# A change to a kernel

A Trainium2 kernel in Tile for eight cores. Each change is traced through the code before it is run; then its result is given, and at the end why.

## The inputs

From the reference program:

~~~python
kernel_name = 'mk_adaln_d1_jaxref_r8_f73b33'
~~~

The reference program's inputs, by name, type and shape, before any split over the cores:

~~~text
L0_attn_x: bfloat16 [16, 256, 256]
L0_attn_g_norm: bfloat16 [256]
L0_attn_Wq: bfloat16 [256, 2048]
L0_attn_Wkv: bfloat16 [256, 256]
L0_attn_Wout: bfloat16 [2048, 256]
L0_attn_g_out: bfloat16 [256]
L0_ffn_W_up: bfloat16 [256, 256]
L0_ffn_W_down: bfloat16 [256, 256]
L0_ffn_W_gate: bfloat16 [8, 256]
L0_ffn_W_expert: bfloat16 [256, 256]
L0_c: bfloat16 [16, 256]
L0_wmod: bfloat16 [256, 1536]
~~~

## The kernel

This version passes the check below.

~~~python
import concourse.bass as bass
import concourse.tile as tile
from concourse import mybir
from concourse.masks import make_identity
from concourse.libnrt import PhysicalAddress, logical_to_physical_core_id
from concourse.replica_groups import get_dma_mask_from_physical
F32 = mybir.dt.float32
BF = mybir.dt.bfloat16
AF = mybir.ActivationFunctionType
OP = mybir.AluOpType
H = 16
EPS = 1e-5
def input_shard_spec():
    m = ("core_a", "core_b", "hbm")
    return {"L0_attn_x": (m, None, None), "L0_c": (m, None)}
def kernel(tc, ins, outs):
    nc = tc.nc
    out = outs[0]
    x = ins["L0_attn_x"]
    c = ins["L0_c"]
    wmod = ins["L0_wmod"]
    g_norm = ins["L0_attn_g_norm"]
    g_out = ins["L0_attn_g_out"]
    Wq = ins["L0_attn_Wq"]
    Wkv = ins["L0_attn_Wkv"]
    Wout = ins["L0_attn_Wout"]
    Wup = ins["L0_ffn_W_up"]
    Wdn = ins["L0_ffn_W_down"]
    Wg = ins["L0_ffn_W_gate"]
    We = ins["L0_ffn_W_expert"]
    V, S, G, T = nc.vector, nc.scalar, nc.gpsimd, nc.tensor
    from contextlib import ExitStack
    PEONLY = {mybir.EngineType.PE}
    with ExitStack() as es:
        es.enter_context(nc.allow_low_precision("bf16 operands with fp32 accumulation"))
        cp = es.enter_context(tc.tile_pool(name="consts", bufs=1))
        wk = es.enter_context(tc.tile_pool(name="work", bufs=2))
        ps_s = es.enter_context(tc.psum_pool(name="ps_s", bufs=3))
        ps_o = es.enter_context(tc.psum_pool(name="ps_o", bufs=2))
        ps_a = es.enter_context(tc.psum_pool(name="ps_a", bufs=2))
        ps_w = es.enter_context(tc.psum_pool(name="ps_w", bufs=1))
        x_sb = cp.tile([128, 4, 256], BF, name="x_sb")
        xr = x.rearrange("b (p t) d -> p b t d", p=128)
        cT = cp.tile([128, 2, 2], BF, name="cT")
        wm = cp.tile([128, 2, 1536], BF, name="wm")
        wmr = wmod.rearrange("(k p) n -> p k n", p=128)
        gn = cp.tile([128, 2], BF, name="gn")
        wq = cp.tile([128, 2, 2048], BF, name="wq")
        wqr = Wq.rearrange("(k p) n -> p k n", p=128)
        wkv = cp.tile([128, 2, 256], BF, name="wkv")
        wo = cp.tile([128, H, 256], BF, name="wo")
        wup = cp.tile([128, 2, 256], BF, name="wup")
        wdn = cp.tile([128, 2, 256], BF, name="wdn")
        we = cp.tile([128, 2, 256], BF, name="we")
        wg = cp.tile([8, 256], BF, name="wg")
        go1 = cp.tile([1, 256], BF, name="go1")
        gob = cp.tile([128, 256], BF, name="gob")
        D = nc.sync
        for k in range(2):
            D.dma_start(out=cT[:, k, :], in_=c[:, k * 128 : (k + 1) * 128].rearrange("b p -> p b"))
        S.dma_start(out=wm[:, :, 0:512], in_=wmr[:, :, 0:512])
        S.preload_act_table_set("natural_log_exp_and_others")
        D.dma_start(out=x_sb[:, 0:2, :], in_=xr[:, 0])
        D.dma_start(out=x_sb[:, 2:4, :], in_=xr[:, 1])
        G.dma_start(out=go1[:], in_=g_out[:].unsqueeze(0))
        G.dma_start(out=gn[:], in_=g_norm.rearrange("(k p) -> p k", p=128))
        D.dma_start(out=wkv[:], in_=Wkv.rearrange("(k p) n -> p k n", p=128))
        D.dma_start(out=wq[:, :, 0:1024], in_=wqr[:, :, 0:1024])
        D.dma_start(out=wm[:, :, 512:1536], in_=wmr[:, :, 512:1536])
        D.dma_start(out=wq[:, :, 1024:2048], in_=wqr[:, :, 1024:2048])
        D.dma_start(out=wup[:], in_=Wup.rearrange("(k p) n -> p k n", p=128))
        D.dma_start(out=wdn[:], in_=Wdn.rearrange("(k p) n -> p k n", p=128))
        D.dma_start(out=we[:], in_=We.rearrange("(k p) n -> p k n", p=128))
        D.dma_start(out=wg[:], in_=Wg[:, :])
        D.dma_start(out=wo[:], in_=Wout.rearrange("(h p) n -> p h n", p=128))
        ones = cp.tile([128, 128], BF, name="ones")
        V.memset(ones[:], 1.0)
        ident = cp.tile([128, 128], BF, name="ident")
        make_identity(nc, ident[:])
        G.partition_broadcast(gob[:], go1[:], channels=128)
        eps_t = cp.tile([128, 1], F32, name="eps_t")
        V.memset(eps_t[:], EPS)
        epsq_t = cp.tile([128, 1], F32, name="epsq_t")
        V.memset(epsq_t[:], 1e-12 / 256.0)
        epsk_t = cp.tile([128, 1], F32, name="epsk_t")
        V.memset(epsk_t[:], 1e-12)
        v_sb = cp.tile([128, 4, 129], BF, name="v_sb")
        V.memset(v_sb[:, :, 128:129], 1.0)
        ec = cp.tile([128, 4], F32, name="ec")
        S.activation(ec[:], cT[:].rearrange("p k b -> p (k b)"), AF.Exp, scale=-1.0)
        V.tensor_scalar(ec[:], ec[:], 1.0, None, OP.add)
        rc = cp.tile([128, 4], F32, name="rc")
        V.reciprocal(rc[:], ec[:])
        sf = cp.tile([128, 4], F32, name="sf")
        V.tensor_mul(sf[:], cT[:].rearrange("p k b -> p (k b)"), rc[:])
        sTb = cp.tile([128, 2, 4, 128], BF, name="sTb")
        for b in range(2):
            V.tensor_copy(sTb[:, 0, b::2, :], sf[:, b::2].unsqueeze(2).to_broadcast([128, 2, 128]))
        def mod_bcast(pool, tag, lo, n, b, parts):
            p = pool.tile([128, 512], F32, name="pm", tag=tag)
            for u in range(parts):
                for k in range(2):
                    T.matmul(p[:, 0:n], lhsT=sTb[:, u, k * 2 + b, :], rhs=wm[:, k, lo : lo + n], start=(u == 0 and k == 0), stop=(u == parts - 1 and k == 1))
            return p
        warm = ps_s.tile([128, 512], F32, name="warm", tag="s")
        for i in range(60):
            T.matmul(warm[:, 0:128], lhsT=ones[:], rhs=ones[:], start=True, stop=True)
        pmod = [mod_bcast(ps_o, "o", 0, 512, b, 1) for b in range(2)]
        def rstd_of(var_ap, n, name):
            l = wk.tile([128, n], F32, name=name + "l", tag=name + "l")
            S.activation(l[:], var_ap, AF.Ln, bias=eps_t[:])
            r = wk.tile([128, n], F32, name=name + "r", tag=name + "r")
            S.activation(r[:], l[:], AF.Exp, scale=-0.5)
            return r
        def stats(src_list, name):
            n = len(src_list)
            mv = wk.tile([128, n, 2], F32, name=name + "mv", tag=name + "mv")
            for i, s in enumerate(src_list):
                st = wk.tile([128, 6], F32, name=name + "st", tag=name + "st", bufs=4)
                V.bn_stats(st[:], s)
                V.bn_aggr(mv[:, i, :], st[:])
            return mv, rstd_of(mv[:, :, 1], n, name)
        xnT = cp.tile([128, 2, 512], BF, name="xnT")
        kT = cp.tile([128, 4, 128], BF, name="kT")
        qs = cp.tile([128, 2, H, 256], BF, name="qs")
        qh = cp.tile([128, 2, H, 256], BF, name="qh")
        gnf = cp.tile([128, 2], F32, name="gnf")
        zt = {}
        def ln1(b):
            ts = [2 * b, 2 * b + 1]
            mv, rs = stats([x_sb[:, t, :] for t in ts], "ln1")
            for i, t in enumerate(ts):
                z = wk.tile([128, 256], F32, name="z", tag="z", bufs=4)
                V.tensor_scalar(z[:], x_sb[:, t, :], mv[:, i, 0:1], rs[:, i : i + 1], OP.subtract, OP.mult)
                zt[t] = z
        def front_v(b):
            ts = [2 * b, 2 * b + 1]
            hs = []
            for i, t in enumerate(ts):
                t1 = wk.tile([128, 256], F32, name="t1", tag="t1", bufs=4)
                V.scalar_tensor_tensor(t1[:], pmod[b][:, 256:512], 1.0, zt[t][:], OP.add, OP.mult)
                h1 = wk.tile([128, 256], F32, name="h1", tag="h1", bufs=4)
                V.tensor_add(h1[:], pmod[b][:, 0:256], t1[:])
                hs.append(h1)
            mv2, rs2 = stats([h[:] for h in hs], "ln2")
            xns = []
            for i, t in enumerate(ts):
                xn = wk.tile([128, 256], BF, name="xn", tag="xn", bufs=4)
                V.tensor_scalar(xn[:], hs[i][:], mv2[:, i, 0:1], rs2[:, i : i + 1], OP.subtract, OP.mult)
                xns.append(xn)
            return xns
        def front_t(b, xns):
            pt = ps_a.tile([128, 2, 256], BF, name="pt", tag="a")
            for i in range(2):
                for k in range(2):
                    T.transpose(pt[:, k, i * 128 : (i + 1) * 128], xns[i][:, k * 128 : (k + 1) * 128], ident[:])
            S.activation(xnT[:, 0, b * 256 : (b + 1) * 256], pt[:, 0, :], AF.Copy, scale=gnf[:, 0:1])
            V.tensor_scalar(xnT[:, 1, b * 256 : (b + 1) * 256], pt[:, 1, :], gnf[:, 1:2], None, OP.mult)
        khs = {}
        def kv_proj(b):
            p = ps_o.tile([128, 2, 256], F32, name="pkv", tag="o")
            kss = wk.tile([128, 2], F32, name="kss", tag="kss")
            for i in range(2):
                t = 2 * b + i
                for k in range(2):
                    T.matmul(p[:, i, :], lhsT=xnT[:, k, t * 128 : (t + 1) * 128], rhs=wkv[:, k, :], start=(k == 0), stop=(k == 1))
                junk = wk.tile([128, 128], BF, name="junk", tag="junk")
                S.activation(junk[:], p[:, i, 0:128], AF.Square, accum_out=kss[:, i : i + 1])
            V.tensor_copy(v_sb[:, 2 * b : 2 * b + 2, 0:128], p[:, :, 128:256])
            kl = wk.tile([128, 2], F32, name="kl", tag="kl")
            S.activation(kl[:], kss[:], AF.Ln, bias=epsk_t[:])
            kr = wk.tile([128, 2], F32, name="kr", tag="kr")
            S.activation(kr[:], kl[:], AF.Exp, scale=-0.5)
            for i in range(2):
                kh = wk.tile([128, 128], BF, name="kh", tag="kh")
                V.tensor_scalar(kh[:], p[:, i, 0:128], kr[:, i : i + 1], None, OP.mult)
                khs[2 * b + i] = kh
        def k_tr(b):
            ptk = ps_o.tile([128, 2, 128], BF, name="ptk", tag="o")
            for i in range(2):
                T.transpose(ptk[:, i, :], khs[2 * b + i][:], ident[:])
            V.tensor_copy(kT[:, 2 * b : 2 * b + 2, :], ptk[:])
        q2s = {}
        def qproj(b, p_):
            p = ps_a.tile([128, 2, 256], F32, name="pq", tag="a")
            for i in range(2):
                h = 2 * p_ + i
                for k in range(2):
                    T.matmul(p[:, i, :], lhsT=wq[:, k, h * 128 : (h + 1) * 128], rhs=xnT[:, k, b * 256 : (b + 1) * 256], start=(k == 0), stop=(k == 1))
            S.copy(qs[:, b, 2 * p_ : 2 * p_ + 2, :], p[:])
            q2 = wk.tile([128, 2, 256], BF, name="q2", tag="q2", bufs=8)
            V.tensor_mul(q2[:], qs[:, b, 2 * p_ : 2 * p_ + 2, :], qs[:, b, 2 * p_ : 2 * p_ + 2, :])
            q2s[b, p_] = q2
        def qnorm(b, g):
            pn = ps_a.tile([128, 2, 256], F32, name="pn", tag="a")
            for j in range(4):
                T.matmul(pn[32 * j : 32 * j + 32, :, :], lhsT=ones[:, 0:32], rhs=q2s[b, g * 4 + j][:], start=True, stop=True, tile_position=(0, 32 * j))
            ln_n = wk.tile([128, 2, 256], F32, name="ln_n", tag="ln_n")
            S.activation(ln_n[:], pn[:], AF.Ln, bias=epsq_t[:])
            rn = wk.tile([128, 2, 256], BF, name="rn", tag="rn")
            S.activation(rn[:], ln_n[:], AF.Exp, scale=-0.5)
            for j in range(4):
                rnb = wk.tile([128, 2, 256], BF, name="rnb", tag="rnb", bufs=4)
                G.partition_broadcast(rnb[:], rn[32 * j : 32 * j + 1, :, :], channels=128)
                hsl = slice(g * 8 + 2 * j, g * 8 + 2 * j + 2)
                V.tensor_mul(qh[:, b, hsl, :], qs[:, b, hsl, :], rnb[:])
        gate = cp.tile([128, 2, 2, 256], F32, name="gate")
        gag = cp.tile([128, 2, 256], F32, name="gag")
        fm = cp.tile([128, 4, 2], F32, name="fm")
        sT = cp.tile([128, 4], BF, name="sT")
        wupT = cp.tile([128, 2, 256], BF, name="wupT")
        wdnR = cp.tile([128, 2, 256], BF, name="wdnR")
        wdnT = cp.tile([128, 2, 2, 256], BF, name="wdnT")
        weg = cp.tile([128, 2, 2, 264], BF, name="weg")
        def late_lo():
            V.tensor_sub(sTb[:, 1], sf[:].unsqueeze(2).to_broadcast([128, 4, 128]), sTb[:, 0])
            V.tensor_copy(sT[:], sf[:])
        def late_gate(b, i):
            p = mod_bcast(ps_s, "s", (512, 1280)[i], 256, b, 2)
            ab = wk.tile([128, 256], F32, name="ab", tag="ab")
            S.activation(ab[:], p[:, 0:256], AF.Abs)
            G.tensor_scalar(ab[:], ab[:], 0.25, None, OP.max)
            sg = wk.tile([128, 256], F32, name="sg", tag="sg")
            V.tensor_scalar(sg[:], p[:, 0:256], 0.0, 2.0, OP.is_ge, OP.mult)
            G.tensor_scalar(sg[:], sg[:], -1.0, None, OP.add)
            G.tensor_mul(gate[:, i, b, :], sg[:], ab[:])
            if i == 0:
                G.tensor_mul(gag[:, b, :], gate[:, 0, b, :], gob[:])
        def late_rest():
            pf = ps_s.tile([128, 4, 2], F32, name="pf", tag="s")
            for j in range(4):
                for k in range(2):
                    T.matmul(pf[:, j, :], lhsT=wm[:, k, 768 + j * 128 : 896 + j * 128], rhs=sT[:, 2 * k : 2 * k + 2], start=(k == 0), stop=(k == 1))
            V.tensor_copy(fm[:, 0:2, :], pf[:, 0:2, :])
            V.tensor_scalar(fm[:, 2:4, :], pf[:, 2:4, :], 1.0, None, OP.add)
            for src, dst in ((wup, wupT), (wdn, wdnR)):
                pw = ps_s.tile([128, 2, 256], BF, name="pw", tag="s")
                for dk in range(2):
                    for ok in range(2):
                        T.transpose(pw[:, dk, ok * 128 : (ok + 1) * 128], src[:, ok, dk * 128 : (dk + 1) * 128], ident[:])
                S.copy(dst[:], pw[:])
            pg = ps_s.tile([128, 2, 8], BF, name="pg", tag="s")
            for k in range(2):
                T.transpose(pg[:, k, :], wg[:, k * 128 : (k + 1) * 128], ident[0:8, 0:8])
            for b in range(2):
                V.tensor_copy(weg[:, b, :, 256:264], pg[:])
                for k in range(2):
                    G.tensor_mul(wdnT[:, b, k, :], wdnR[:, k, :], gate[:, 1, b, :])
                    G.tensor_mul(weg[:, b, k, 0:256], we[:, k, :], gate[:, 1, b, :])
        mine = cp.tile([128, 4, 256], BF, name="mine")
        every = cp.tile([128, 8, 4, 256], BF, name="every")
        rden = cp.tile([128, 32, 2], F32, name="rden")
        ov = out.rearrange("(r b) (p t) d -> p r b t d", b=2, p=128)
        units = [(b, t, p) for b in range(2) for t in range(2) for p in range(8)]
        As, os_, pts, oTs, pws = {}, {}, {}, {}, {}
        def sim(u):
            b, t, p = units[u]
            ps = ps_s.tile([128, 2, 2, 128], F32, name="ps", tag="s")
            A = wk.tile([128, 2, 2, 128], BF, name="A", tag="A", bufs=3)
            for kc in range(2):
                T.matmul(ps[:, kc, :, :], lhsT=kT[:, b * 2 + kc, :], rhs=qh[:, b, 2 * p : 2 * p + 2, t * 128 : (t + 1) * 128], start=True, stop=True)
            S.activation(A[:], ps[:], AF.Exp, scale=16.0)
            As[u] = A
        def av(u):
            b, t, p = units[u]
            po = ps_o.tile([128, 2, 256], F32, name="po", tag="o")
            for i in range(2):
                for kc in range(2):
                    T.matmul(po[:, i, 0:129], lhsT=As[u][:, kc, i, :], rhs=v_sb[:, b * 2 + kc, :], start=(kc == 0), stop=(kc == 1))
            V.reciprocal(rden[:, u, :], po[:, :, 128])
            o = wk.tile([128, 2, 128], BF, name="o", tag="o", bufs=4)
            V.tensor_mul(o[:], po[:, :, 0:128], rden[:, u, :].unsqueeze(2).to_broadcast([128, 2, 128]))
            os_[u] = o
        def otr(u):
            if u % 2 == 0:
                pts[u // 2] = ps_a.tile([128, 4, 128], BF, name="po2", tag="a")
            pt = pts[u // 2]
            for i in range(2):
                T.transpose(pt[:, (u % 2) * 2 + i, :], os_[u][:, i, :], ident[:])
            if u % 2 == 1:
                oT = wk.tile([128, 4, 128], BF, name="oT", tag="oT", bufs=4)
                S.copy(oT[:], pt[:])
                oTs[u // 2] = oT
        def wout(u2):
            b, t, p = units[2 * u2]
            if p == 0:
                pws[2 * b + t] = ps_w.tile([128, 256], F32, name="pwo", tag="w")
            pw = pws[2 * b + t]
            for i in range(4):
                h = 2 * p + i
                T.matmul(pw[:], lhsT=oTs[u2][:, i, :], rhs=wo[:, h, :], start=(h == 0), stop=(h == H - 1))
        st_ = {}
        def ffn_ln(t):
            b = t // 2
            pw = pws[t]
            mv, rs = stats([pw[:]], "ln3")
            t2 = wk.tile([128, 256], F32, name="t2", tag="t2")
            V.scalar_tensor_tensor(t2[:], pw[:], mv[:, 0, 0:1], gag[:, b, :], OP.subtract, OP.mult)
            x1 = wk.tile([128, 256], F32, name="x1", tag="x1", bufs=4)
            V.scalar_tensor_tensor(x1[:], t2[:], rs[:], x_sb[:, t, :], OP.mult, OP.add)
            mv, rs = stats([x1[:]], "ln4")
            y = wk.tile([128, 256], BF, name="y", tag="y")
            V.tensor_scalar(y[:], x1[:], mv[:, 0, 0:1], rs[:], OP.subtract, OP.mult)
            st_[t] = (x1, y)
        def ffn_tr(t):
            b = t // 2
            x1, y = st_[t]
            pt = ps_a.tile([128, 2, 128], BF, name="pt2", tag="a")
            for k in range(2):
                T.transpose(pt[:, k, :], y[:, k * 128 : (k + 1) * 128], ident[:])
            hT = wk.tile([128, 2, 128], BF, name="hT", tag="hT")
            S.activation(hT[:, 0, :], pt[:, 0, :], AF.Identity, scale=fm[:, 2, b : b + 1], bias=fm[:, 0, b : b + 1])
            V.tensor_scalar(hT[:, 1, :], pt[:, 1, :], fm[:, 3, b : b + 1], fm[:, 1, b : b + 1], OP.mult, OP.add)
            st_[t] = (x1, hT)
        def ffn_up(t):
            b = t // 2
            x1, hT = st_[t]
            pu = ps_a.tile([128, 2, 128], F32, name="pu", tag="a")
            for ok in range(2):
                for k in range(2):
                    T.matmul(pu[:, ok, :], lhsT=wupT[:, k, ok * 128 : (ok + 1) * 128], rhs=hT[:, k, :], start=(k == 0), stop=(k == 1))
            uT = wk.tile([128, 2, 128], BF, name="uT", tag="uT")
            S.activation(uT[:], pu[:], AF.Relu)
            pe = ps_a.tile([128, 264], F32, name="pe", tag="a")
            for k in range(2):
                T.matmul(pe[:], lhsT=hT[:, k, :], rhs=weg[:, b, k, :], start=(k == 0), stop=(k == 1))
            m8 = wk.tile([128, 8], F32, name="m8", tag="m8")
            V.max(m8[:], pe[:, 256:264])
            nm = wk.tile([128, 1], F32, name="nm", tag="nm")
            V.tensor_scalar(nm[:], m8[:, 0:1], -1.0, None, OP.mult)
            e2 = wk.tile([128, 2], F32, name="e2", tag="e2")
            es_ = wk.tile([128, 1], F32, name="es_", tag="es_")
            S.activation(e2[:], m8[:, 0:2], AF.Exp, bias=nm[:], accum_out=es_[:])
            er = wk.tile([128, 1], F32, name="er", tag="er")
            V.reciprocal(er[:], es_[:])
            sw = wk.tile([128, 1], F32, name="sw", tag="sw")
            V.tensor_mul(sw[:], es_[:], er[:])
            t3 = wk.tile([128, 256], F32, name="t3", tag="t3")
            V.scalar_tensor_tensor(t3[:], pe[:, 0:256], sw[:], x1[:], OP.mult, OP.add)
            st_[t] = (t3, uT)
        def ffn_dn(t):
            b = t // 2
            t3, uT = st_[t]
            pdn = ps_a.tile([128, 256], F32, name="pdn", tag="a")
            for ok in range(2):
                T.matmul(pdn[:], lhsT=uT[:, ok, :], rhs=wdnT[:, b, ok, :], start=(ok == 0), stop=(ok == 1))
            V.tensor_add(mine[:, t, :], pdn[:], t3[:])
        def send(cc):
            for arm in tc.SwitchCoreId([mybir.EngineType.Pool, mybir.EngineType.SP], n=128):
                r = arm.logical % 8
                dst = logical_to_physical_core_id(arm.logical - r, arm.node_id_4)
                pa = PhysicalAddress.from_phys(dst, node_id=arm.node_id_4)
                mask = get_dma_mask_from_physical(int(arm) % 128, dst)
                for t in range(4):
                    if r != 0:
                        cc.remote_dma(every[:, r, t, :], mine[:, t, :], remote_sem=cc.sems[t], pid=pa.pnc, routing_id=pa.rid, dma_engine_mask=mask)
                    else:
                        nc.sync.dma_start(out=ov[:, 0, t // 2, t % 2], in_=mine[:, t, :])
                        if t == 0:
                            cc.wait_entry_barrier(synchronizes=[every[:]])
                        n = 0
                        for q in range(1, 8):
                            src = logical_to_physical_core_id(arm.logical + q, arm.node_id_4)
                            n += bin(get_dma_mask_from_physical(src, int(arm) % 128)).count("1")
                        cc.wait_inc(cc.sems[t], n, acquire=[every[:, :, t, :]])
                        nc.sync.dma_start(out=ov[:, 1:8, t // 2, t % 2], in_=every[:, 1:8, t, :])
        with tc.collective(replica_groups=[list(range(8))], shared_outs=[every[:]], sems=4) as cc:
            ln1(0)
            xn0 = front_v(0)
            V.tensor_copy(gnf[:], gn[:])
            front_t(0, xn0)
            with tc.manual_schedule(engines=PEONLY):
                qproj(0, 0)
                kv_proj(0)
                qproj(0, 1)
                qproj(0, 2)
                k_tr(0)
                ln1(1)
                xn1 = front_v(1)
                late_lo()
                qproj(0, 3)
                qproj(0, 4)
                qnorm(0, 0)
                late_gate(0, 0)
                qproj(0, 5)
                front_t(1, xn1)
                late_gate(0, 1)
                qproj(0, 6)
                kv_proj(1)
                qproj(0, 7)
                k_tr(1)
                late_gate(1, 0)
                late_gate(1, 1)
                qnorm(0, 1)
                late_rest()
                n = 32
                for s in range(n + 16):
                    if s < n:
                        sim(s)
                    if s < 8:
                        qproj(1, s)
                    if s == 4:
                        qnorm(1, 0)
                    if s == 8:
                        qnorm(1, 1)
                    if 0 <= s - 1 < n:
                        av(s - 1)
                    if 0 <= s - 2 < n:
                        otr(s - 2)
                    u = s - 4
                    if 0 <= u < n and u % 2 == 1:
                        wout(u // 2)
                    for t in range(4):
                        e = s - (8 * t + 11)
                        if e == 0:
                            ffn_ln(t)
                        if e == 4:
                            ffn_tr(t)
                        if e == 5:
                            ffn_up(t)
                        if e == 6:
                            ffn_dn(t)
            send(cc)
~~~

## The check

Each version is built for the chip and then run in the instruction-level simulator with its race detector on. The run must end, and the outputs must be finite and agree with the reference within bounds. A version can fail by a data race, a semaphore race, a deadlock, NaN or inf, wrong values, a read of memory that it has not written, or a refusal by the build. The simulator fills memory that was never written with NaN and refuses most reads of bytes that still belong to an earlier tile. Tile gives a tile its slot at its first write; tiles of one tag take their slots in the order in which the code first writes them, while other ready work may be reordered; a deadlock over slots is found when the kernel is built.

## Change 1, to the kernel above

~~~diff
--- before.py
+++ after.py
@@ -2,6 +2,7 @@
 import concourse.tile as tile
 from concourse import mybir
 from concourse.masks import make_identity
+from concourse.library_config import all_libraries
 from concourse.libnrt import PhysicalAddress, logical_to_physical_core_id
 from concourse.replica_groups import get_dma_mask_from_physical
 F32 = mybir.dt.float32
@@ -31,6 +32,7 @@
     V, S, G, T = nc.vector, nc.scalar, nc.gpsimd, nc.tensor
     from contextlib import ExitStack
     PEONLY = {mybir.EngineType.PE}
+    FRONT = {mybir.EngineType.PE, mybir.EngineType.DVE, mybir.EngineType.Activation}
     with ExitStack() as es:
         es.enter_context(nc.allow_low_precision("bf16 operands with fp32 accumulation"))
         cp = es.enter_context(tc.tile_pool(name="consts", bufs=1))
@@ -56,18 +58,18 @@
         go1 = cp.tile([1, 256], BF, name="go1")
         gob = cp.tile([128, 256], BF, name="gob")
         D = nc.sync
-        for k in range(2):
-            D.dma_start(out=cT[:, k, :], in_=c[:, k * 128 : (k + 1) * 128].rearrange("b p -> p b"))
+        D.dma_start(out=cT[:, 0, :], in_=c[:, 0:128].rearrange("b p -> p b"))
+        S.dma_start(out=cT[:, 1, :], in_=c[:, 128:256].rearrange("b p -> p b"))
+        D.dma_start(out=x_sb[:, 0:2, :], in_=xr[:, 0])
         S.dma_start(out=wm[:, :, 0:512], in_=wmr[:, :, 0:512])
         S.preload_act_table_set("natural_log_exp_and_others")
-        D.dma_start(out=x_sb[:, 0:2, :], in_=xr[:, 0])
         D.dma_start(out=x_sb[:, 2:4, :], in_=xr[:, 1])
+        D.dma_start(out=wm[:, :, 512:1536], in_=wmr[:, :, 512:1536])
+        D.dma_start(out=wkv[:], in_=Wkv.rearrange("(k p) n -> p k n", p=128))
+        D.dma_start(out=gn[:], in_=g_norm.rearrange("(k p) -> p k", p=128))
+        D.dma_start(out=wq[:, :, 0:1024], in_=wqr[:, :, 0:1024])
+        D.dma_start(out=wq[:, :, 1024:2048], in_=wqr[:, :, 1024:2048])
         G.dma_start(out=go1[:], in_=g_out[:].unsqueeze(0))
-        G.dma_start(out=gn[:], in_=g_norm.rearrange("(k p) -> p k", p=128))
-        D.dma_start(out=wkv[:], in_=Wkv.rearrange("(k p) n -> p k n", p=128))
-        D.dma_start(out=wq[:, :, 0:1024], in_=wqr[:, :, 0:1024])
-        D.dma_start(out=wm[:, :, 512:1536], in_=wmr[:, :, 512:1536])
-        D.dma_start(out=wq[:, :, 1024:2048], in_=wqr[:, :, 1024:2048])
         D.dma_start(out=wup[:], in_=Wup.rearrange("(k p) n -> p k n", p=128))
         D.dma_start(out=wdn[:], in_=Wdn.rearrange("(k p) n -> p k n", p=128))
         D.dma_start(out=we[:], in_=We.rearrange("(k p) n -> p k n", p=128))
@@ -77,6 +79,7 @@
         V.memset(ones[:], 1.0)
         ident = cp.tile([128, 128], BF, name="ident")
         make_identity(nc, ident[:])
+        G.load_library(all_libraries[10])
         G.partition_broadcast(gob[:], go1[:], channels=128)
         eps_t = cp.tile([128, 1], F32, name="eps_t")
         V.memset(eps_t[:], EPS)
@@ -84,28 +87,33 @@
         V.memset(epsq_t[:], 1e-12 / 256.0)
         epsk_t = cp.tile([128, 1], F32, name="epsk_t")
         V.memset(epsk_t[:], 1e-12)
+        zero_t = cp.tile([128, 1], F32, name="zero_t")
+        V.memset(zero_t[:], 0.0)
         v_sb = cp.tile([128, 4, 129], BF, name="v_sb")
         V.memset(v_sb[:, :, 128:129], 1.0)
         ec = cp.tile([128, 4], F32, name="ec")
-        S.activation(ec[:], cT[:].rearrange("p k b -> p (k b)"), AF.Exp, scale=-1.0)
-        V.tensor_scalar(ec[:], ec[:], 1.0, None, OP.add)
         rc = cp.tile([128, 4], F32, name="rc")
-        V.reciprocal(rc[:], ec[:])
         sf = cp.tile([128, 4], F32, name="sf")
-        V.tensor_mul(sf[:], cT[:].rearrange("p k b -> p (k b)"), rc[:])
         sTb = cp.tile([128, 2, 4, 128], BF, name="sTb")
-        for b in range(2):
-            V.tensor_copy(sTb[:, 0, b::2, :], sf[:, b::2].unsqueeze(2).to_broadcast([128, 2, 128]))
+        sT = cp.tile([128, 4], BF, name="sT")
+        def silu():
+            cf = cT[:].rearrange("p k b -> p (k b)")
+            S.activation(ec[:], cf, AF.Exp, scale=-1.0)
+            V.tensor_scalar(ec[:], ec[:], 1.0, None, OP.add)
+            V.reciprocal(rc[:], ec[:])
+            V.tensor_mul(sf[:], cf, rc[:])
+            V.tensor_copy(sTb[:, 0, 0::2, :], sf[:, 0::2].unsqueeze(2).to_broadcast([128, 2, 128]))
+            S.copy(sTb[:, 0, 1::2, :], sf[:, 1::2].unsqueeze(2).to_broadcast([128, 2, 128]))
+        def silu_lo():
+            for i in range(4):
+                S.activation(sTb[:, 1, i, :], sTb[:, 0, i, :], AF.Identity, scale=-1.0, bias=sf[:, i : i + 1])
         def mod_bcast(pool, tag, lo, n, b, parts):
             p = pool.tile([128, 512], F32, name="pm", tag=tag)
             for u in range(parts):
                 for k in range(2):
                     T.matmul(p[:, 0:n], lhsT=sTb[:, u, k * 2 + b, :], rhs=wm[:, k, lo : lo + n], start=(u == 0 and k == 0), stop=(u == parts - 1 and k == 1))
             return p
-        warm = ps_s.tile([128, 512], F32, name="warm", tag="s")
-        for i in range(60):
-            T.matmul(warm[:, 0:128], lhsT=ones[:], rhs=ones[:], start=True, stop=True)
-        pmod = [mod_bcast(ps_o, "o", 0, 512, b, 1) for b in range(2)]
+        pmod = {}
         def rstd_of(var_ap, n, name):
             l = wk.tile([128, n], F32, name=name + "l", tag=name + "l")
             S.activation(l[:], var_ap, AF.Ln, bias=eps_t[:])
@@ -126,27 +134,54 @@
         qh = cp.tile([128, 2, H, 256], BF, name="qh")
         gnf = cp.tile([128, 2], F32, name="gnf")
         zt = {}
-        def ln1(b):
+        def ln1_stats(b):
             ts = [2 * b, 2 * b + 1]
-            mv, rs = stats([x_sb[:, t, :] for t in ts], "ln1")
+            mv = wk.tile([128, 2, 2], F32, name="mv1", tag="mv1")
             for i, t in enumerate(ts):
+                st = wk.tile([128, 6], F32, name="st1", tag="st1", bufs=4)
+                V.bn_stats(st[:], x_sb[:, t, :])
+                V.bn_aggr(mv[:, i, :], st[:])
+            return mv, rstd_of(mv[:, :, 1], 2, "ln1")
+        def ln1_z(b, mv, rs, acts):
+            for i in range(2):
+                t = 2 * b + i
                 z = wk.tile([128, 256], F32, name="z", tag="z", bufs=4)
-                V.tensor_scalar(z[:], x_sb[:, t, :], mv[:, i, 0:1], rs[:, i : i + 1], OP.subtract, OP.mult)
+                if acts[i]:
+                    nm = wk.tile([128, 1], F32, name="nmr", tag="nmr")
+                    V.scalar_tensor_tensor(nm[:], mv[:, i, 0:1], -1.0, rs[:, i : i + 1], OP.mult, OP.mult)
+                    S.activation(z[:], x_sb[:, t, :], AF.Identity, scale=rs[:, i : i + 1], bias=nm[:])
+                else:
+                    V.tensor_scalar(z[:], x_sb[:, t, :], mv[:, i, 0:1], rs[:, i : i + 1], OP.subtract, OP.mult)
                 zt[t] = z
-        def front_v(b):
-            ts = [2 * b, 2 * b + 1]
-            hs = []
-            for i, t in enumerate(ts):
+        def front_h(b):
+            t1s, hs = [], []
+            for i in range(2):
                 t1 = wk.tile([128, 256], F32, name="t1", tag="t1", bufs=4)
-                V.scalar_tensor_tensor(t1[:], pmod[b][:, 256:512], 1.0, zt[t][:], OP.add, OP.mult)
+                V.scalar_tensor_tensor(t1[:], pmod[b][:, 256:512], 1.0, zt[2 * b + i][:], OP.add, OP.mult)
+                t1s.append(t1)
+            for i in range(2):
                 h1 = wk.tile([128, 256], F32, name="h1", tag="h1", bufs=4)
-                V.tensor_add(h1[:], pmod[b][:, 0:256], t1[:])
+                V.tensor_add(h1[:], pmod[b][:, 0:256], t1s[i][:])
                 hs.append(h1)
-            mv2, rs2 = stats([h[:] for h in hs], "ln2")
+            mv = wk.tile([128, 2, 2], F32, name="mv2", tag="mv2")
+            sts = []
+            for i in range(2):
+                st = wk.tile([128, 6], F32, name="st2", tag="st2", bufs=4)
+                V.bn_stats(st[:], hs[i][:])
+                sts.append(st)
+            for i in range(2):
+                V.bn_aggr(mv[:, i, :], sts[i][:])
+            return hs, mv, rstd_of(mv[:, :, 1], 2, "ln2")
+        def front_x(b, hs, mv, rs, acts):
             xns = []
-            for i, t in enumerate(ts):
+            for i in range(2):
                 xn = wk.tile([128, 256], BF, name="xn", tag="xn", bufs=4)
-                V.tensor_scalar(xn[:], hs[i][:], mv2[:, i, 0:1], rs2[:, i : i + 1], OP.subtract, OP.mult)
+                if acts[i]:
+                    nm = wk.tile([128, 1], F32, name="nmx", tag="nmx")
+                    V.scalar_tensor_tensor(nm[:], mv[:, i, 0:1], -1.0, rs[:, i : i + 1], OP.mult, OP.mult)
+                    S.activation(xn[:], hs[i][:], AF.Identity, scale=rs[:, i : i + 1], bias=nm[:])
+                else:
+                    V.tensor_scalar(xn[:], hs[i][:], mv[:, i, 0:1], rs[:, i : i + 1], OP.subtract, OP.mult)
                 xns.append(xn)
             return xns
         def front_t(b, xns):
@@ -181,15 +216,15 @@
                 T.transpose(ptk[:, i, :], khs[2 * b + i][:], ident[:])
             V.tensor_copy(kT[:, 2 * b : 2 * b + 2, :], ptk[:])
         q2s = {}
-        def qproj(b, p_):
-            p = ps_a.tile([128, 2, 256], F32, name="pq", tag="a")
+        def qproj(b, p_, pool=None, tag="a", sq=None):
+            p = (pool or ps_a).tile([128, 2, 256], F32, name="pq", tag=tag)
             for i in range(2):
                 h = 2 * p_ + i
                 for k in range(2):
                     T.matmul(p[:, i, :], lhsT=wq[:, k, h * 128 : (h + 1) * 128], rhs=xnT[:, k, b * 256 : (b + 1) * 256], start=(k == 0), stop=(k == 1))
             S.copy(qs[:, b, 2 * p_ : 2 * p_ + 2, :], p[:])
             q2 = wk.tile([128, 2, 256], BF, name="q2", tag="q2", bufs=8)
-            V.tensor_mul(q2[:], qs[:, b, 2 * p_ : 2 * p_ + 2, :], qs[:, b, 2 * p_ : 2 * p_ + 2, :])
+            (sq or V).tensor_mul(q2[:], qs[:, b, 2 * p_ : 2 * p_ + 2, :], qs[:, b, 2 * p_ : 2 * p_ + 2, :])
             q2s[b, p_] = q2
         def qnorm(b, g):
             pn = ps_a.tile([128, 2, 256], F32, name="pn", tag="a")
@@ -207,26 +242,28 @@
         gate = cp.tile([128, 2, 2, 256], F32, name="gate")
         gag = cp.tile([128, 2, 256], F32, name="gag")
         fm = cp.tile([128, 4, 2], F32, name="fm")
-        sT = cp.tile([128, 4], BF, name="sT")
         wupT = cp.tile([128, 2, 256], BF, name="wupT")
         wdnR = cp.tile([128, 2, 256], BF, name="wdnR")
         wdnT = cp.tile([128, 2, 2, 256], BF, name="wdnT")
         weg = cp.tile([128, 2, 2, 264], BF, name="weg")
-        def late_lo():
-            V.tensor_sub(sTb[:, 1], sf[:].unsqueeze(2).to_broadcast([128, 4, 128]), sTb[:, 0])
-            V.tensor_copy(sT[:], sf[:])
-        def late_gate(b, i):
-            p = mod_bcast(ps_s, "s", (512, 1280)[i], 256, b, 2)
-            ab = wk.tile([128, 256], F32, name="ab", tag="ab")
-            S.activation(ab[:], p[:, 0:256], AF.Abs)
-            G.tensor_scalar(ab[:], ab[:], 0.25, None, OP.max)
-            sg = wk.tile([128, 256], F32, name="sg", tag="sg")
-            V.tensor_scalar(sg[:], p[:, 0:256], 0.0, 2.0, OP.is_ge, OP.mult)
-            G.tensor_scalar(sg[:], sg[:], -1.0, None, OP.add)
-            G.tensor_mul(gate[:, i, b, :], sg[:], ab[:])
-            if i == 0:
-                G.tensor_mul(gag[:, b, :], gate[:, 0, b, :], gob[:])
+        pgs = {}
+        def gate_mm(b):
+            p = ps_s.tile([128, 2, 256], F32, name="pgate", tag="s")
+            for i, lo in enumerate((512, 1280)):
+                for u in range(2):
+                    for k in range(2):
+                        T.matmul(p[:, i, :], lhsT=sTb[:, u, k * 2 + b, :], rhs=wm[:, k, lo : lo + 256], start=(u == 0 and k == 0), stop=(u == 1 and k == 1))
+            pgs[b] = p
+        def gate_ev(b):
+            p = pgs[b]
+            ab = wk.tile([128, 2, 256], F32, name="ab", tag="ab")
+            S.activation(ab[:], p[:], AF.Abs, scale=2.0)
+            sg = wk.tile([128, 2, 256], F32, name="sg", tag="sg")
+            V.tensor_scalar(sg[:], p[:], 0.0, -0.5, OP.is_ge, OP.add)
+            V.scalar_tensor_tensor(gate[:, :, b, :], ab[:], 0.5, sg[:], OP.max, OP.mult)
+            G.tensor_mul(gag[:, b, :], gate[:, 0, b, :], gob[:])
         def late_rest():
+            S.copy(sT[:], sf[:])
             pf = ps_s.tile([128, 4, 2], F32, name="pf", tag="s")
             for j in range(4):
                 for k in range(2):
@@ -252,21 +289,45 @@
         rden = cp.tile([128, 32, 2], F32, name="rden")
         ov = out.rearrange("(r b) (p t) d -> p r b t d", b=2, p=128)
         units = [(b, t, p) for b in range(2) for t in range(2) for p in range(8)]
-        As, os_, pts, oTs, pws = {}, {}, {}, {}, {}
+        Aq, os_, pts, oTs, pws, rdbs = {}, {}, {}, {}, {}, {}
+        denmax = cp.tile([128, 4], F32, name="denmax")
+        rsum = cp.tile([128, 4], F32, name="rsum")
         def sim(u):
             b, t, p = units[u]
             ps = ps_s.tile([128, 2, 2, 128], F32, name="ps", tag="s")
-            A = wk.tile([128, 2, 2, 128], BF, name="A", tag="A", bufs=3)
+            if u % 2 == 0:
+                Aq[u // 2] = wk.tile([128, 2, 4, 128], BF, name="A", tag="A", bufs=8)
             for kc in range(2):
                 T.matmul(ps[:, kc, :, :], lhsT=kT[:, b * 2 + kc, :], rhs=qh[:, b, 2 * p : 2 * p + 2, t * 128 : (t + 1) * 128], start=True, stop=True)
-            S.activation(A[:], ps[:], AF.Exp, scale=16.0)
-            As[u] = A
+            i = 2 * (u % 2)
+            S.activation(Aq[u // 2][:, :, i : i + 2, :], ps[:], AF.Exp, scale=16.0)
+        def den(tl):
+            pd = ps_a.tile([128, 4, 128], F32, name="pd", tag="a")
+            for kc in range(2):
+                for j in range(4):
+                    T.matmul(pd[32 * j : 32 * j + 32, :, :], lhsT=ones[:, 0:32], rhs=Aq[4 * tl + j][:, kc, :, :], start=(kc == 0), stop=(kc == 1), tile_position=(0, 32 * j))
+            ld = wk.tile([128, 512], F32, name="ld", tag="ln_n")
+            S.activation(ld[:], pd[:].rearrange("p h q -> p (h q)"), AF.Ln, bias=zero_t[:])
+            rd = wk.tile([128, 512], BF, name="rd", tag="rn")
+            S.activation(rd[:], ld[:], AF.Exp, scale=-1.0)
+            for j in range(4):
+                rdb = wk.tile([128, 4, 128], BF, name="rdb", tag="rnb", bufs=4)
+                G.partition_broadcast(rdb[:], rd[32 * j : 32 * j + 1, :], channels=128)
+                rdbs[4 * tl + j] = rdb
+        def av_t(qd):
+            b = qd // 8
+            po = ps_o.tile([128, 4, 128], F32, name="po", tag="o")
+            for kc in range(2):
+                T.matmul(po[:], lhsT=v_sb[:, b * 2 + kc, 0:128], rhs=Aq[qd][:, kc, :, :], start=(kc == 0), stop=(kc == 1))
+            oT = wk.tile([128, 4, 128], BF, name="oT", tag="oT", bufs=4)
+            V.tensor_mul(oT[:], po[:], rdbs[qd][:])
+            oTs[qd] = oT
         def av(u):
             b, t, p = units[u]
             po = ps_o.tile([128, 2, 256], F32, name="po", tag="o")
             for i in range(2):
                 for kc in range(2):
-                    T.matmul(po[:, i, 0:129], lhsT=As[u][:, kc, i, :], rhs=v_sb[:, b * 2 + kc, :], start=(kc == 0), stop=(kc == 1))
+                    T.matmul(po[:, i, 0:129], lhsT=Aq[u // 2][:, kc, 2 * (u % 2) + i, :], rhs=v_sb[:, b * 2 + kc, :], start=(kc == 0), stop=(kc == 1))
             V.reciprocal(rden[:, u, :], po[:, :, 128])
             o = wk.tile([128, 2, 128], BF, name="o", tag="o", bufs=4)
             V.tensor_mul(o[:], po[:, :, 0:128], rden[:, u, :].unsqueeze(2).to_broadcast([128, 2, 128]))
@@ -281,14 +342,14 @@
                 oT = wk.tile([128, 4, 128], BF, name="oT", tag="oT", bufs=4)
                 S.copy(oT[:], pt[:])
                 oTs[u // 2] = oT
-        def wout(u2):
-            b, t, p = units[2 * u2]
+        def wout(qd):
+            b, t, p = units[2 * qd]
             if p == 0:
                 pws[2 * b + t] = ps_w.tile([128, 256], F32, name="pwo", tag="w")
             pw = pws[2 * b + t]
             for i in range(4):
                 h = 2 * p + i
-                T.matmul(pw[:], lhsT=oTs[u2][:, i, :], rhs=wo[:, h, :], start=(h == 0), stop=(h == H - 1))
+                T.matmul(pw[:], lhsT=oTs[qd][:, i, :], rhs=wo[:, h, :], start=(h == 0), stop=(h == H - 1))
         st_ = {}
         def ffn_ln(t):
             b = t // 2
@@ -365,59 +426,80 @@
                         cc.wait_inc(cc.sems[t], n, acquire=[every[:, :, t, :]])
                         nc.sync.dma_start(out=ov[:, 1:8, t // 2, t % 2], in_=every[:, 1:8, t, :])
         with tc.collective(replica_groups=[list(range(8))], shared_outs=[every[:]], sems=4) as cc:
-            ln1(0)
-            xn0 = front_v(0)
-            V.tensor_copy(gnf[:], gn[:])
-            front_t(0, xn0)
+            with tc.manual_schedule(engines=FRONT):
+                warm = ps_s.tile([128, 512], F32, name="warm", tag="s")
+                for i in range(32):
+                    T.matmul(warm[:, 0:128], lhsT=ones[:], rhs=ones[:], start=True, stop=True)
+                silu()
+                mv0, rs0 = ln1_stats(0)
+                for b in range(2):
+                    pmod[b] = mod_bcast(ps_o, "o", 0, 512, b, 1)
+                ln1_z(0, mv0, rs0, (0, 1))
+                silu_lo()
+                gate_mm(0)
+                hs, mv2, rs2 = front_h(0)
+                mv1, rs1 = ln1_stats(1)
+                xn0 = front_x(0, hs, mv2, rs2, (0, 0))
+                S.copy(gnf[:], gn[:])
+                front_t(0, xn0)
             with tc.manual_schedule(engines=PEONLY):
+                ln1_z(1, mv1, rs1, (1, 1))
                 qproj(0, 0)
+                qproj(0, 1)
                 kv_proj(0)
-                qproj(0, 1)
-                qproj(0, 2)
+                qproj(0, 2, ps_s, "s")
+                hs, mv2, rs2 = front_h(1)
+                qproj(0, 3, ps_s, "s")
+                xn1 = front_x(1, hs, mv2, rs2, (1, 1))
+                gate_ev(0)
+                gate_mm(1)
+                qproj(0, 4)
                 k_tr(0)
-                ln1(1)
-                xn1 = front_v(1)
-                late_lo()
-                qproj(0, 3)
-                qproj(0, 4)
                 qnorm(0, 0)
-                late_gate(0, 0)
-                qproj(0, 5)
+                qproj(0, 5, ps_s, "s")
                 front_t(1, xn1)
-                late_gate(0, 1)
-                qproj(0, 6)
+                qproj(0, 6, sq=G)
+                gate_ev(1)
                 kv_proj(1)
-                qproj(0, 7)
-                k_tr(1)
-                late_gate(1, 0)
-                late_gate(1, 1)
+                qproj(0, 7, ps_s, "s")
                 qnorm(0, 1)
-                late_rest()
                 n = 32
                 for s in range(n + 16):
                     if s < n:
                         sim(s)
                     if s < 8:
-                        qproj(1, s)
-                    if s == 4:
+                        qproj(1, s, sq=(V, G)[s % 2])
+                    if s == 2:
+                        k_tr(1)
+                    if s == 5:
                         qnorm(1, 0)
-                    if s == 8:
+                    if s == 9:
                         qnorm(1, 1)
-                    if 0 <= s - 1 < n:
+                    if s == 11:
+                        late_rest()
+                    for tl in range(2):
+                        e = s - 8 * tl - 9
+                        if e == 0:
+                            den(tl)
+                        if 4 <= e < 8:
+                            av_t(4 * tl + e - 4)
+                        if 6 <= e < 10:
+                            wout(4 * tl + e - 6)
+                    if 16 <= s - 1 < n:
                         av(s - 1)
-                    if 0 <= s - 2 < n:
+                    if 16 <= s - 2 < n:
                         otr(s - 2)
                     u = s - 4
-                    if 0 <= u < n and u % 2 == 1:
+                    if 16 <= u < n and u % 2 == 1:
                         wout(u // 2)
                     for t in range(4):
-                        e = s - (8 * t + 11)
+                        e = s - ((18, 26, 27, 35)[t])
                         if e == 0:
                             ffn_ln(t)
-                        if e == 4:
+                        if e == 5:
                             ffn_tr(t)
-                        if e == 5:
+                        if e == 6:
                             ffn_up(t)
-                        if e == 6:
+                        if e == 7:
                             ffn_dn(t)
             send(cc)
~~~

### Trace

1. Hunks in order.
- Imports `all_libraries`; adds `FRONT`, naming PE, DVE and Activation.
- DMA reorder: `cT` halves go to SP and ACT queues; `gn` moves from Pool to SP; `wm` tail moves up.
- `G.load_library(all_libraries[10])` is added before the first `partition_broadcast`.
- `zero_t` is added; `silu`/`silu_lo` replace the inline SiLU and `late_lo`; `sT` moves up.
- `warm` and `pmod` move into the FRONT block.
- `ln1`, `front_v` split into `ln1_stats`, `ln1_z`, `front_h`, `front_x`, with new tags `mv1`, `st1`, `mv2`, `st2`, `nmr`, `nmx`.
- `qproj` takes a pool, tag and squaring engine.
- `gate_mm`/`gate_ev` replace `late_gate`; one PSUM tile `[128, 2, 256]` holds both gates.
- `A` becomes a quad tile `[128, 2, 4, 128]`, `bufs=8`; `den` and `av_t` are new; `denmax`, `rsum` are declared.
- `wout` is renamed inside only; the main loop has new timings for `den`, `av_t`, `wout`, `av`, `otr`, `ffn_*`.
- Pools are not altered: `ps_s` 3, `ps_o` 2, `ps_a` 2, `ps_w` 1, eight banks in all.

2. DMA hunk. Both `cT` halves are written before `S.activation(ec[:], cf, ...)`; Tile tracks the two writers. `gn` is read by `S.copy(gnf[:], gn[:])` after its DMA. Every weight still has one load. Moving queues costs only time.

3. SiLU. `S.copy` fills `sTb[:, 0, 1::2]`, DVE fills `0::2`, so all four entries have a writer. `silu_lo` writes `sTb[:, 1, i] = sf - sTb[:, 0, i]` through Identity with scale -1 and bias `sf`; that is the old subtraction. `sT` is written in `late_rest` just before the `pf` matmuls read it.

4. Gate. The old value is sign times max(|x|, 0.25). New: `ab = |2x|`, `sg = ±0.5`, and `max(ab, 0.5) * sg` = ±max(|x|, 0.25). Equal. In `gate_mm` the two halves of one bank run one after the other, i=0 finishing its four matmuls before i=1's `start`. A PSUM page of the Trainium skill says `first_mm` clears bits and leaves data, so half 0 survives. The inputs of `scalar_tensor_tensor` are in SBUF, and Pool's `gag` product has no PSUM operand.

5. FRONT slots. `warm` takes one `s` slot and is never read later; `pmod[0]`, `pmod[1]` take both `o` slots; `gate_mm(0)` takes a second `s` slot. Could `kv_proj(0)` stall for an `o` slot? It needs `pmod[0]` released, whose last reads are in `front_h(0)`, earlier in DVE order and independent of later PE work. `k_tr(0)` needs another slot: `pkv` is freed by ACT and DVE reads, `pmod[1]` by `front_h(1)`, neither behind PE. `pq` for (0,2), (0,3), then `gate_mm(1)`, rotate over three `s` slots; `pgs[0]` is freed by `gate_ev(0)`, which waits on no later matmul. These all drain.

6. `q2`, eight slots. `qnorm(0,0)` frees pairs 0-3 and `qnorm(0,1)` frees 4-7 before s=0. `qproj(1,0)` to `(1,7)` run at s=0..7 into freed slots; `qnorm(1,0)` at s=5 reads 0-3, `qnorm(1,1)` at s=9 reads 4-7. All written by then. `k_tr(1)` at s=2 precedes `sim(16)`, the first reader of `kT[:, 2:4]`.

7. `A`, eight slots. Quad q is first written at s=2q. Quad 8 (s=16) needs quad 0, last read by `av_t(0)` at s=13. Quad 12 (s=24) needs quad 4, last read by `av_t(4)` at s=21. Quad 15 (s=30) needs quad 7, read at s=24. Every reader is earlier in PE order, so this ring does not lock.

8. `den(0)` at s=9 reads quads 0-3, complete at s=7. Column tiles j write distinct quadrants 32j, so each `start` clears its own quadrant only. `rd[32j]` holds quad j's reciprocal sums. The broadcast gives `[128, 4, 128]` from a `[1, 512]` source: same element count, other dims; whether the builder minds is not shown by the printed lines. `av_t` computes v transposed times A, [d, heads, q], the layout `otr` used to produce; `qd // 8` is 0 for quads 0-7. The arithmetic holds.

9. `wout` and the single `w` slot. Does any second accumulator open before the first closes? First path: `e = s - 8 * tl - 9`, `if 6 <= e < 10: wout(4 * tl + e - 6)`. For tl=0, s=15..18 gives `wout(0..3)`, `pws[0]`, read by `ffn_ln(0)` at s=18. For tl=1, e = s-17, so s=23..26 gives `wout(4..7)`, `pws[1]`.
Second path: `u = s - 4`, `if 16 <= u < n and u % 2 == 1: wout(u // 2)`. u=17 at s=21 gives `wout(8)`; u=19, 21, 23 at s=23, 25, 27 give `wout(9)`, `wout(10)`, `wout(11)`.
`units[16]` is (1, 0, 0), so `wout(8)` has p=0 and allocates `pws[2]` at s=21. `units[8]` is (0, 1, 0), so `wout(4)` has p=0 and allocates `pws[1]` at s=23.

10. Following it by hand. At s=21 `pws[2]`'s first matmul takes the one slot of `ps_w`, freed by `ffn_ln(0)`. At s=23 the tl loop comes before the u line, so PE's next matmul on tag `w` is `wout(4)`, first write of `pws[1]`. It needs `pws[2]` released. That release waits on `wout(9)`, which sits later in the same step s=23, on `wout(11)` at s=27 and on the reads of `ffn_ln(2)` at s=27. All those matmuls stand behind `wout(4)` on PE.

11. Could the scheduler step round it? The loop is inside `tc.manual_schedule(engines=PEONLY)`, so PE keeps code order, and tiles of one tag are first written in code order anyway: `pws[2]` before `pws[1]`. `bufs=1` leaves no second slot, and the pool line is outside the diff. The wait is circular on every schedule.

12. Remaining. `ffn_ln(1)` at s=26 follows `wout(7)` in that step, and `ffn_ln(2)` at s=27 follows `wout(11)`; these are consistent but never reached. `denmax` and `rsum` have no reader. `all_libraries[10]` cannot be judged from the printed lines.

13. Weighing. The `ps_w` cycle is certain on every schedule. A builder objection to the broadcast shape or library index would come sooner, but nothing printed supports one. The forecast is a deadlock over the single `w` slot, found at build time.

Verdict before the run: it deadlocks (chance of passing: 3 in 100).

### Result

The version deadlocked.

~~~text
concourse.bass_interp.DeadlockException: Deadlock detected!
Tile pwo_960 (needed by I-961, InstMatmult from kernel.py::352) is waiting for a slot of tag 'w' of pool 'ps_w' (bufs=1); all of that tag's slots are held by pwo_925.
If the tiles on a line above must be live at the same time, raise bufs= for their tag or give some of them another tag.
Core 0, ins I-962, InstMatmult from kernel.py::352 deadlocked waiting for instruction I-961, InstMatmult from kernel.py::352 to start in instruction I-962
Core 0, ins I-963, InstMatmult from kernel.py::352 deadlocked waiting for instruction I-962, InstMatmult from kernel.py::352 to start in instruction I-963
Core 0, ins I-966, InstMatmult from kernel.py::330 deadlocked waiting for instruction I-964, InstMatmult from kernel.py::352 to start in instruction I-966
Core 0, ins I-967, InstMatmult from kernel.py::330 deadlocked waiting for instruction I-966, InstMatmult from kernel.py::330 to start in instruction I-967
Core 0, ins I-968, InstMatmult from kernel.py::330 deadlocked waiting for instruction I-967, InstMatmult from kernel.py::330 to start in instruction I-968
Core 0, ins I-970, InstReciprocal from kernel.py::331 deadlocked waiting for instruction I-967, InstMatmult from kernel.py::330 to complete in instruction I-970
Core 0, ins I-970, InstReciprocal from kernel.py::331 deadlocked waiting for instruction I-969, InstMatmult from kernels/t
~~~

## Trying a fix

Steps 9 to 11 found it: pwo_925 is pws[2], opened by wout(8) at s=21, and pwo_960 is pws[1], whose first matmul I-961 waits in wout(4) at s=23. A repair must close pws[1] before pws[2] opens; later wouts need no ninth bank.

~~~diff
--- before.py
+++ after.py
@@ -490,9 +490,9 @@
                     if 16 <= s - 2 < n:
                         otr(s - 2)
-                    u = s - 4
+                    u = s - 9
                     if 16 <= u < n and u % 2 == 1:
                         wout(u // 2)
                     for t in range(4):
-                        e = s - ((18, 26, 27, 35)[t])
+                        e = s - ((18, 26, 32, 40)[t])
                         if e == 0:
                             ffn_ln(t)
~~~

Now wout(7) and wout(8) run in that order at s=26, and wout(11) and wout(15) at s=32 and s=40, beside their ffn_ln. The last ffn_dn falls at s=47, inside the loop. Risk lies in the four oT slots: quads 10, 7, 11 and 12 wait for wout(5), (6), (7) and (8), all reachable on PE. Values of the new denominator path, hidden until now, are the larger doubt. Chance of passing: 77 in 100.

The patched version passed the check.

The patched version passed, though it was not run on a chip. The patch cures the fault: the groups in the `w` slot no longer interleave. The `wout` calls for quads 8 to 15 stand five steps later in the code, and so do `ffn_ln(2)`, `ffn_ln(3)` and the ffn calls that follow them. "A repair must close pws[1] before pws[2] opens" is too strong: closing `pws[2]` before `pws[1]` opens would also break the cycle. No run tested the two changed lines apart.

## Why change 1 failed

The deciding rule comes from the code and the message: with `bufs=1`, a second accumulator gets the slot only after the first has been released, and on PE, where it is held to code order, the matmuls that finish the first may not stand behind the second's first matmul. Before the change one path, `u = s - 4`, ran `wout` for the quads in order, so each row tile's group ended before the next began.

On a chip. The build stops while the instructions are being ordered, so no program exists and nothing reaches a chip.

The trace in hindsight. The forecast was right, for the right cause. Steps 9 to 11 decided it by listing s for both `wout` paths; recounted, s=15..18, 23..26 and 21, 23, 25, 27 all hold. Step 2 is false where it says "Every weight still has one load": `wm` and `wq` have two each, on disjoint columns; nothing hangs on it. Steps 8 and 12 left two doubts on unseen builder behaviour: the `[1, 512]` source broadcast to `[128, 4, 128]`, and `all_libraries[10]`. The patched version keeps both lines and passed, which settles them for the check. The trace did not examine the `oT` ring; its `bufs=4` sufficed in the patched version.

To carry over. When a loop gains a second path that opens tiles of a one-slot accumulator tag, list the trip at which each path opens and closes its tile, and, on an engine held to code order, check that no tile opens between another's first and last matmul. The reads that release the first tile must not depend on work behind the second's first matmul either.
